# A change to a kernel

A Trainium2 kernel in Tile for eight cores. Each change is traced through the code before it is run; then its result is given, and at the end why.

## The inputs

From the reference program:

~~~python
kernel_name = 'mk_perceiver_d1_seqx_r8_e53472'
~~~

The reference program's inputs, by name, type and shape, before any split over the cores:

~~~text
x: bfloat16 [32, 64, 128]
ctx_1024: bfloat16 [32, 1601, 128]
L0_xattn_Wq: bfloat16 [128, 128]
L0_xattn_bq: bfloat16 [128]
L0_xattn_Wk: bfloat16 [128, 128]
L0_xattn_bk: bfloat16 [128]
L0_xattn_Wv: bfloat16 [128, 128]
L0_xattn_bv: bfloat16 [128]
L0_xattn_Wo: bfloat16 [128, 128]
L0_attn_w_qkv: bfloat16 [128, 384]
L0_attn_b_qkv: bfloat16 [384]
L0_attn_a_q: bfloat16 [8, 16]
L0_attn_b_q: bfloat16 [16, 8]
L0_attn_a_v: bfloat16 [8, 16]
L0_attn_b_v: bfloat16 [16, 8]
L0_attn_w_proj: bfloat16 [128, 128]
L0_attn_b_proj: bfloat16 [128]
L0_ffn_gate_w: bfloat16 [8, 128]
L0_ffn_w1: bfloat16 [8, 512, 128]
L0_ffn_w2: bfloat16 [8, 128, 512]
L0_ffn_w3: bfloat16 [8, 512, 128]
~~~

## The kernel

This version passes the check below.

~~~python
import concourse.bass as bass
from concourse import mybir
from concourse.kernels.custom_comms.mesh import tile_mesh_allgather_device
F32 = mybir.dt.float32
BF = mybir.dt.bfloat16
AF = mybir.ActivationFunctionType
ALU = mybir.AluOpType
AX = mybir.AxisListType
B, N, E, H, M = 4, 64, 128, 16, 1601
SCALE = 8 ** -0.5
SHIFT = -60.0
KAPQ, KAPK = 6.5, 8.0
GROUPS = ((0, 1), (2,), (3,))
SHARD = ("core_a", "core_b", "hbm")
def input_shard_spec():
    return {"x": (SHARD, None, None), "ctx_1024": (SHARD, None, None)}
def bc(ap, axis, n):
    return ap.unsqueeze(axis).broadcast_to([*ap.shape[:axis], n, *ap.shape[axis:]])
class K:
    def __init__(self, tc, ins, outs):
        self.tc, self.nc, self.ins, self.outs = tc, tc.nc, ins, outs
        self.uid = 0
    def sb(self, shape, dt, name, tag=None, bufs=None):
        kw = {}
        if bufs:
            kw["bufs"] = bufs
        return self.pool.tile(shape, dt, name=name, tag=tag or name, **kw)
    def pkv(self, shape, dt=F32):
        return self.psk.tile(shape, dt, name="pk", tag="pk")
    def pm(self, shape, dt=F32, g=0):
        if g == 2:
            return self.pss.tile(shape, dt, name="s", tag="s")
        return self.psm.tile(shape, dt, name="pm", tag="pm")
    def load(self):
        nc, ins = self.nc, self.ins
        nc.scalar.preload_act_table_set("exp_and_others")
        self.ctxT = [self.sb([128, M], BF, f"ctxT{b}") for b in range(B)]
        self.xin = self.sb([128, 2, E], BF, "xin")
        self.wnat = self.sb([128, 4, E], BF, "wnat")
        self.rowsA = self.sb([5, E], BF, "rowsA")
        self.rowsB = self.sb([12, E], BF, "rowsB")
        self.wqkv = self.sb([128, 384], BF, "wqkv")
        self.wproj = self.sb([128, E], BF, "wproj")
        self.bproj = self.sb([1, E], BF, "bproj")
        self.w1T = self.sb([128, 4096], BF, "w1T")
        self.w3T = self.sb([128, 4096], BF, "w3T")
        self.w2T = self.sb([128, 4, 1024], BF, "w2T")
        def ctx(b, lo, hi):
            nc.sync.dma_start_transpose(out=self.ctxT[b][:, lo:hi], in_=ins["ctx_1024"][b][lo:hi, :])
        def wl(q, i, k):
            q.dma_start(out=self.wnat[:, i, :], in_=ins["L0_xattn_" + k][:, :])
        nc.scalar.dma_start(out=self.xin[:], in_=ins["x"].rearrange("(g b) n d -> (b n) g d", b=2))
        ctx(0, 0, 512)
        self.xr = self.sb([64, 2, E], BF, "xr")
        wl(nc.scalar, 0, "Wk")
        wl(nc.scalar, 1, "Wq")
        wl(nc.scalar, 2, "Wv")
        ctx(0, 512, 1600)
        nc.sync.dma_start(out=self.rowsA[0:4, :], in_=ins["ctx_1024"][:, 1600, :])
        for b in range(1, B):
            ctx(b, 0, 1600)
        nc.sync.dma_start_transpose(out=self.w1T[:], in_=ins["L0_ffn_w1"].rearrange("e h d -> (e h) d"))
        nc.sync.dma_start_transpose(out=self.w3T[:], in_=ins["L0_ffn_w3"].rearrange("e h d -> (e h) d"))
        nc.sync.dma_start_transpose(out=self.w2T[:], in_=ins["L0_ffn_w2"].rearrange("e d h -> (e d) h"))
        self.consts0()
    def load2(self):
        nc, ins = self.nc, self.ins
        g = nc.gpsimd
        row = lambda n, lo, hi, at: g.dma_start(out=self.rowsB[at : at + (hi - lo) // 128, :], in_=ins[n][lo:hi].rearrange("(o d) -> o d", d=128))
        g.dma_start(out=self.xr[:], in_=ins["x"][2:4].rearrange("b n d -> n b d"))
        g.dma_start(out=self.wnat[:, 3, :], in_=ins["L0_xattn_Wo"][:, :])
        row("L0_xattn_bv", 0, 128, 0)
        row("L0_attn_b_qkv", 0, 384, 1)
        g.dma_start(out=self.rowsB[4:12, :], in_=ins["L0_ffn_gate_w"][:, :])
        g.dma_start(out=self.wqkv[:], in_=ins["L0_attn_w_qkv"][:, :])
        g.dma_start(out=self.wproj[:], in_=ins["L0_attn_w_proj"][:, :])
        g.dma_start(out=self.bproj[:], in_=ins["L0_attn_b_proj"].rearrange("(o d) -> o d", o=1))
        self.lora = {}
        for k in ("q", "v"):
            a = self.sb([8, 16], BF, "la" + k)
            b_ = self.sb([16, 8], BF, "lb" + k)
            g.dma_start(out=a[:], in_=ins["L0_attn_a_" + k][:, :])
            g.dma_start(out=b_[:], in_=ins["L0_attn_b_" + k][:, :])
            self.lora[k] = (a, b_)
    def consts0(self):
        g = self.nc.gpsimd
        g.dma_start(out=self.rowsA[4:5, :], in_=self.ins["L0_xattn_bq"].rearrange("(o d) -> o d", o=1))
        self.half = self.sb([128, 1], F32, "half")
        g.memset(self.half[:], -0.5)
        self.ident = self.sb([128, 128], BF, "ident")
        g.memset(self.ident[:], 0.0)
        g.affine_select(out=self.ident[:], in_=self.ident[:], pattern=[[-1, 128]], base=0, channel_multiplier=1, compare_op=ALU.not_equal, fill=1.0)
        m16 = self.sb([128, 16], BF, "m16")
        g.memset(m16[:], 1.0)
        g.affine_select(out=m16[:], in_=m16[:], pattern=[[-8, 16]], base=0, channel_multiplier=1, compare_op=ALU.is_ge, fill=0.0)
        g.affine_select(out=m16[:], in_=m16[:], pattern=[[8, 16]], base=7, channel_multiplier=-1, compare_op=ALU.is_ge, fill=0.0)
        self.m16 = m16
    def consts1(self):
        v = self.nc.vector
        self.vaug = [self.sb([128, 13, 8, 17], BF, f"vaug{b}") for b in range(B)]
        self.v2aug = [self.sb([128, 8, 17], BF, f"v2aug{b}") for b in range(3)]
        for t in self.vaug:
            v.memset(t[:, :, :, 16:17], 1.0)
        v.memset(self.v2aug[0][:, :, 16:17], 1.0)
        for t in self.v2aug[1:]:
            v.memset(t[:], 0.0)
            for i in range(2):
                v.memset(t[64 * i : 64 * i + 64, 4 * i : 4 * i + 4, 16:17], 1.0)
        self.ones = self.sb([1, 128], BF, "ones")
        v.memset(self.ones[:], 1.0)
    def masks(self):
        nc = self.nc
        m16 = self.m16
        self.mask8 = self.sb([128, 8], BF, "mask8")
        nc.vector.tensor_add(self.mask8[:], m16[:, 0:8], m16[:, 8:16])
        self.par = self.sb([128, 2], F32, "par")
        nc.vector.tensor_reduce(out=self.par[:], in_=m16[:].rearrange("p (a b) -> p b a", b=2), axis=AX.X, op=ALU.add)
    def prep_w(self, i):
        nc = self.nc
        ps = self.pm([128, E], BF)
        nc.tensor.transpose(ps[:], self.wnat[:, i, :], self.ident[:])
        nc.vector.tensor_copy(self.wT[:, i, :], ps[:])
    def prep_rows(self):
        nc = self.nc
        ps = self.pm([128, 5], BF)
        nc.tensor.transpose(ps[:], self.rowsA[:], self.ident[0:5, 0:5])
        self.colsA = self.sb([128, 5], BF, "colsA")
        nc.vector.tensor_copy(self.colsA[:], ps[:])
        self.bqf0 = self.sb([128, 1], F32, "bqf0")
        nc.vector.tensor_copy(self.bqf0[:], self.colsA[:, 4:5])
    def prep2(self):
        nc = self.nc
        self.prep_w(3)
        yield
        ps = self.pm([128, 12], BF)
        nc.tensor.transpose(ps[:], self.rowsB[:], self.ident[0:12, 0:12])
        self.cols = self.sb([128, 12], BF, "cols")
        nc.vector.tensor_copy(self.cols[:], ps[:])
        self.gateT = self.cols[:, 4:12]
        self.wo2 = self.sb([128, 2, E], BF, "wo2")
        self.wp2 = self.sb([128, 2, E], BF, "wp2")
        for hh in range(2):
            nc.vector.tensor_scalar(out=self.wo2[:, hh, :], in0=self.wT[:, 3, :], scalar1=self.par[:, hh : hh + 1], scalar2=None, op0=ALU.mult)
            nc.vector.tensor_scalar(out=self.wp2[:, hh, :], in0=self.wproj[:], scalar1=self.par[:, hh : hh + 1], scalar2=None, op0=ALU.mult)
        yield
        i8 = self.ident[0:8, 0:8]
        r8 = self.sb([8, 16, 8], BF, "r8")
        nc.vector.tensor_copy(r8[:], bc(i8, 1, 16))
        self.wqv = self.sb([128, 2, E], BF, "wqv")
        self.bqv = self.sb([128, 2], BF, "bqv")
        self.bqf = self.sb([128, 2], F32, "bqf")
        for i, k in enumerate(("q", "v")):
            a, b_ = self.lora[k]
            bt = self.sb([16, 16, 8], BF, "bt" + k)
            nc.vector.tensor_copy(bt[:], bc(b_[:], 1, 16))
            yield
            ps = self.pm([16, 128])
            nc.tensor.matmul(ps[:], a[:], r8[:].rearrange("p a b -> p (a b)"), start=True, stop=True)
            aT = self.sb([16, 128], BF, "aT" + k)
            nc.vector.tensor_scalar(out=aT[:], in0=ps[:], scalar1=2.0, scalar2=None, op0=ALU.mult)
            yield
            ps2 = self.pm([128, 128])
            nc.tensor.matmul(ps2[:], aT[:], bt[:].rearrange("p a b -> p (a b)"), start=True, stop=True)
            m = self.sb([128, 16, 8], F32, "bdf" + k)
            nc.vector.tensor_tensor(out=m[:], in0=ps2[:].rearrange("p (a b) -> p a b", b=8), in1=bc(self.m16[:], 2, 8), op=ALU.mult)
            mb = self.sb([128, 128], BF, "bdm" + k)
            nc.vector.tensor_add(mb[:], m[:].rearrange("p a b -> p (a b)"), self.ident[:])
            wsl = self.wqkv[:, 0:128] if k == "q" else self.wqkv[:, 256:384]
            yield
            ps3 = self.pm([128, 128], BF)
            nc.tensor.transpose(ps3[:], wsl, self.ident[:])
            wt = self.sb([128, 128], BF, "wt" + k)
            nc.vector.tensor_copy(wt[:], ps3[:])
            yield
            ps4 = self.pm([128, 130])
            nc.tensor.matmul(ps4[:, 0:128], wt[:], mb[:], start=True, stop=True)
            nc.tensor.matmul(ps4[:, 128:129], mb[:], self.cols[:, 1 + 2 * i : 2 + 2 * i], start=True, stop=True)
            nc.vector.tensor_copy(self.wqv[:, i, :], ps4[:, 0:128])
            nc.vector.tensor_copy(self.bqv[:, i : i + 1], ps4[:, 128:129])
            nc.vector.tensor_copy(self.bqf[:, i : i + 1], ps4[:, 128:129])
            yield
        ps = self.pm([128, 2, E])
        nc.tensor.matmul(ps[:, 0, :], self.cols[:, 0:1].broadcast_to([128, 128]), self.wT[:, 3, :], start=True, stop=True)
        nc.tensor.matmul(ps[:, 1, :], self.bqv[:, 1:2].broadcast_to([128, 128]), self.wproj[:], start=True, stop=False)
        nc.tensor.matmul(ps[:, 1, :], self.ones[:], self.bproj[:], start=False, stop=True)
        self.crow = self.sb([128, 2, E], F32, "crow")
        nc.vector.tensor_copy(self.crow[:], ps[:])
        xc0 = self.sb([128, E], F32, "xc0")
        nc.gpsimd.tensor_tensor(xc0[:], self.xin[:, 0, :], self.crow[:, 0, :], ALU.add)
        xcr = self.sb([64, 2, E], F32, "xcr")
        nc.gpsimd.tensor_tensor(xcr[:], self.xr[:], bc(self.crow[0:64, 0, :], 1, 2), ALU.add)
        self.xc = [xc0[:], xcr[:, 0, :], xcr[:, 1, :]]
        yield
    def layernorm(self, x, tag, g=0):
        nc = self.nc
        nt = x.shape[0]
        tag = f"{tag}{nt}"
        st = self.sb([nt, 6], F32, "st" + tag, bufs=2)
        mv = self.sb([nt, 2], F32, "mv" + tag, bufs=2)
        nc.vector.bn_stats(st[:], x)
        nc.vector.bn_aggr(mv[:], st[:])
        ve = self.sb([nt, 1], F32, "ve" + tag, bufs=2)
        nc.vector.tensor_scalar(out=ve[:], in0=mv[:, 1:2], scalar1=1e-5, scalar2=None, op0=ALU.add)
        rs = self.sb([nt, 1], F32, "rs" + tag, bufs=2)
        if tag[0] == "b" and g == 0:
            self.hold = self.last_pool.ins
        nc.gpsimd.tensor_tensor(rs[:], ve[:], self.half[:nt], ALU.pow)
        yield
        if tag[0] != "a":
            yield
        xn = self.sb([nt, E], BF, "xn" + tag, bufs=2)
        nc.vector.tensor_scalar(out=xn[:], in0=x, scalar1=mv[:, 0:1], scalar2=rs[:, 0:1], op0=ALU.subtract, op1=ALU.mult)
        yield
        ps = self.pm([128, nt], BF, g)
        nc.tensor.transpose(ps[:], xn[:], self.ident[:nt, :nt])
        t = self.sb([128, nt], BF, "tp" + tag, bufs=2)
        nc.vector.tensor_copy(t[:], ps[:])
        self.xnat = xn
        yield
        return t
    def clampq(self, qps, bias, tag):
        nc = self.nc
        qc = self.sb([128, 128], BF, "qc" + tag, bufs=2)
        nc.vector.tensor_scalar(out=qc[:], in0=qps, scalar1=bias, scalar2=KAPQ, op0=ALU.add, op1=ALU.min)
        nc.vector.tensor_scalar(out=qc[:], in0=qc[:], scalar1=-KAPQ, scalar2=None, op0=ALU.max)
        return qc
    def blockdiag(self, qc, bp, eng, tag, mask):
        nh = mask.shape[1]
        bd = self.sb([128, nh, 64], BF, f"bd{tag}{bp}", bufs=2)
        q = qc[:, bp * 64 : bp * 64 + 64]
        for h0 in range(0, nh, 8):
            self.last_pool = eng.tensor_tensor(out=bd[:, h0 : h0 + 8], in0=bc(q, 1, 8), in1=bc(mask[:, h0 : h0 + 8], 2, 64), op=ALU.mult)
        return bd
    def q_pair(self, g):
        nc = self.nc
        xnT = yield from self.layernorm(self.xin[:, g, :], "a")
        ps = self.pm([128, 128])
        nc.tensor.matmul(ps[:], self.wT[:, 1, :], xnT[:], start=True, stop=True)
        qc = self.clampq(ps[:], self.bqf0[:], "a")
        yield
        if g == 0:
            self.bds[0] = self.blockdiag(qc, 0, nc.vector, "a", self.mask8)
            yield
        else:
            self.bds[2] = self.blockdiag(qc, 0, nc.gpsimd, "a", self.mask8)
        self.bds[2 * g + 1] = self.blockdiag(qc, 1, nc.gpsimd, "a", self.mask8)
    def kmat(self, b, c0):
        lo, hi = c0 * 128, min(M, c0 * 128 + 512)
        ps = self.pkv([128, 512])
        self.nc.tensor.matmul(ps[:, : hi - lo], self.wT[:, 0, :], self.ctxT[b][:, lo:hi], start=True, stop=True)
        return ps
    def kevac(self, b, c0, ps):
        lo, hi = c0 * 128, min(M, c0 * 128 + 512)
        if b not in self.kt:
            self.kt[b] = self.sb([128, M], BF, f"kt{b}")
        self.nc.vector.tensor_scalar(out=self.kt[b][:, lo:hi], in0=ps[:, : hi - lo], scalar1=KAPK, scalar2=-KAPK, op0=ALU.min, op1=ALU.max)
    def kv(self, b):
        nc = self.nc
        for c0 in range(0, 13, 4):
            lo, hi = c0 * 128, min(M, c0 * 128 + 512)
            if c0 == 8:
                nc.vector.tensor_copy(self.ctxT[b][:, 1600:1601], self.colsA[:, b : b + 1])
            if b + c0 > 0:
                self.kevac(b, c0, self.kmat(b, c0))
                yield
            ps = self.pkv([128, 4, 8, 16])
            nch = min(4, 13 - c0)
            for j in range(nch):
                k0, k1 = (c0 + j) * 128, min(M, (c0 + j) * 128 + 128)
                nc.tensor.matmul(ps[: k1 - k0, j].rearrange("p a b -> p (a b)"), self.ctxT[b][:, k0:k1], self.wT[:, 2, :], start=True, stop=True)
            kp = 128 if nch == 4 else 65
            nc.vector.tensor_copy(self.vaug[b][:kp, c0 : c0 + nch, :, 0:16], ps[:kp, :nch])
            yield
    def scores(self, b, c):
        nc = self.nc
        k0, k1 = c * 128, min(M, c * 128 + 128)
        kp = k1 - k0
        bdf = self.bds[b][:].rearrange("p a n -> p (a n)")
        s = self.pss.tile([128, 1024], F32, name="s", tag="s")
        for i in range(2):
            nc.tensor.matmul(s[:kp, i * 512 : i * 512 + 512], self.kt[b][64 * i : 64 * i + 64, k0:k1], bdf[64 * i : 64 * i + 64, :], start=True, stop=True)
        return s, kp, (b, c)
    def exp(self, s, kp, _):
        p = self.sb([128, 1024], BF, "p", bufs=6)
        self.nc.scalar.activation(p[:kp, :], s[:kp, :], AF.Exp, scale=SCALE, bias=SHIFT)
        return p
    def av(self, b, c, kp, p):
        if c == 0:
            self.po[b] = self.pso.tile([128, 8, 32], F32, name="po", tag="po")
        po = self.po[b]
        v = self.vaug[b][:kp, c].rearrange("p a b -> p (a b)")
        for hp in range(8):
            n = min(32, 136 - 17 * hp)
            self.nc.tensor.matmul(po[:, hp, 0:n], p[:kp, hp * 128 : hp * 128 + 128], v[:, 17 * hp : 17 * hp + n], start=(c == 0 and hp == 0), stop=(c == 12 and hp == 7), skip_group_check=True)
    def normalise1(self, po, tag):
        nc = self.nc
        rd = self.sb([128, 8], F32, "rd" + tag, bufs=2)
        nc.vector.reciprocal(rd[:], po[:, :, 16])
        on = self.sb([128, 8, 16], BF, "on" + tag, bufs=2)
        nc.vector.tensor_tensor(out=on[:], in0=po[:, :, 0:16], in1=bc(rd[:], 2, 16), op=ALU.mult)
        return on
    def normalise2(self, on, tag, g=0):
        nc = self.nc
        ps = self.pkv([128, 128], BF) if tag == "x" else self.pm([128, 128], BF, g)
        nc.tensor.transpose(ps[:], on[:].rearrange("p a b -> p (a b)"), self.ident[:])
        t = self.sb([128, 128], BF, "ot" + tag, bufs=2)
        nc.vector.tensor_copy(t[:], ps[:])
        return t
    def project(self, ots, w2, g):
        ps = self.pm([64 * len(ots), 128], F32, g)
        for bp in range(len(ots)):
            for hh in range(2):
                self.nc.tensor.matmul(ps[64 * bp : 64 * bp + 64, :], ots[bp][:, hh * 64 : hh * 64 + 64], w2[:, hh, :], start=(hh == 0), stop=(hh == 1))
        return ps
    def self_scores(self, kc, bd):
        s = self.pss.tile([128, 1024], F32, name="s", tag="s")
        for i in range(2):
            for bp in range(len(bd)):
                o = s[64 * bp : 64 * bp + 64, i * 512 : i * 512 + 512] if len(bd) == 2 else s[64 * i : 64 * i + 64, 0:512]
                self.nc.tensor.matmul(o, kc[64 * i : 64 * i + 64, bp * 64 : bp * 64 + 64], bd[bp][64 * i : 64 * i + 64].rearrange("p a n -> p (a n)"), start=True, stop=True)
        return s
    def self_exp(self, s, nb):
        p = self.sb([128, 1024], BF, "p", bufs=6)
        n = 512 * nb
        self.last_exp = self.nc.scalar.activation(p[:, :n], s[:, :n], AF.Exp, scale=SCALE, bias=SHIFT)
        return p
    def tail(self, g):
        nc = self.nc
        bs = GROUPS[g]
        nb = len(bs)
        nt = 64 * nb
        def sb(shape, dt, name):
            return self.sb(shape, dt, f"{name}_{nt}", bufs=2)
        ps = self.project([self.ots[b] for b in bs], self.wo2, g)
        x1 = sb([nt, E], F32, "x1")
        nc.vector.tensor_add(x1[:], ps[:], self.xc[g])
        xnT = yield from self.layernorm(x1[:], "b", g)
        x1c = sb([nt, E], F32, "x1c")
        nc.gpsimd.tensor_tensor(x1c[:], x1[:], self.crow[:nt, 1, :], ALU.add)
        ps = self.pm([128, 3, 128], F32, g)
        nc.tensor.matmul(ps[:, 0, :nt], self.wqv[:, 0, :], xnT[:], start=True, stop=True)
        nc.tensor.matmul(ps[:, 1, :nt], self.wqkv[:, 128:256], xnT[:], start=True, stop=True)
        for i in range(2 // nb):
            vc = slice(64 * i, 64 * i + 64) if nb == 1 else slice(0, 128)
            nc.tensor.matmul(ps[64 * i : 64 * i + nt, 2, vc], xnT[:], self.wqv[:, 1, vc], start=True, stop=True)
        qc = sb([128, nt], BF, "qcb")
        nc.vector.tensor_scalar(out=qc[:], in0=ps[:, 0, :nt], scalar1=self.bqf[:, 0:1], scalar2=KAPQ, op0=ALU.add, op1=ALU.min)
        kc = sb([128, nt], BF, "kc")
        nc.vector.tensor_scalar(out=kc[:], in0=ps[:, 1, :nt], scalar1=KAPK, scalar2=-KAPK, op0=ALU.min, op1=ALU.max)
        bd = []
        for bp in range(nb):
            t = sb([128, 8, 64], BF, f"bdb{bp}")
            nc.vector.scalar_tensor_tensor(out=t[:], in0=bc(qc[:, bp * 64 : bp * 64 + 64], 1, 8), scalar=-KAPQ, in1=bc(self.mask8[:], 2, 64), op0=ALU.max, op1=ALU.mult)
            bd.append(t)
        va = self.v2aug[g]
        v = ps[:, 2, :].rearrange("p (a b) -> p a b", b=16)
        if nb == 2:
            nc.vector.tensor_copy(va[:, :, 0:16], v)
        else:
            for i in range(2):
                nc.vector.tensor_copy(va[64 * i : 64 * i + 64, 4 * i : 4 * i + 4, 0:16], v[64 * i : 64 * i + 64, 4 * i : 4 * i + 4])
        yield
        if self.in_main:
            yield
            self.extra = (kc, bd)
            while self.extra is not None:
                yield
            p = self.p2
            yield
        else:
            p = self.self_exp(self.self_scores(kc, bd), nb)
        ons = []
        for bp in range(nb):
            po = self.pm([128, 8, 17], F32, g)
            for hp in range(8):
                r, c = (slice(64 * bp, 64 * bp + 64), hp * 128) if nb == 2 else (slice(0, 128), hp % 4 * 128)
                nc.tensor.matmul(po[:, hp, :], p[r, c : c + 128], va[r, hp, :], start=(hp == 0), stop=(hp == 7), skip_group_check=True)
            ons.append(self.normalise1(po, "b"))
            yield
        ots = []
        for bp in range(nb):
            ots.append(self.normalise2(ons[bp], "b", g))
        yield
        ps = self.project(ots, self.wp2, g)
        x2 = sb([nt, E], F32, "x2")
        nc.vector.tensor_add(x2[:], ps[:], x1c[:])
        xT = yield from self.layernorm(x2[:], "c", g)
        xn = self.xnat
        ps = self.pm([nt, 8], F32, g)
        nc.tensor.matmul(ps[:], xT[:], self.gateT, start=True, stop=True)
        sc = sb([nt, 8], F32, "sc")
        nc.vector.tensor_copy(sc[:], ps[:])
        top = sb([nt, 8], F32, "top")
        nc.vector.max(top[:], sc[:])
        mid = sb([nt, 1], F32, "mid")
        nc.vector.tensor_scalar(out=mid[:], in0=top[:, 0:1], scalar1=top[:, 1:2], scalar2=-0.5, op0=ALU.add, op1=ALU.mult)
        yield
        ex = sb([nt, 8], F32, "ex")
        nc.scalar.activation(ex[:], sc[:], AF.Tanh, bias=mid[:, 0:1])
        em = sb([nt, 8], F32, "em")
        nc.vector.tensor_scalar(out=em[:], in0=sc[:], scalar1=top[:, 1:2], scalar2=0.5, op0=ALU.is_ge, op1=ALU.mult)
        yield
        cw = sb([nt, 8], BF, "cw")
        nc.vector.scalar_tensor_tensor(out=cw[:], in0=ex[:], scalar=1.0, in1=em[:], op0=ALU.add, op1=ALU.mult)
        dg = sb([nt, 8, nt], BF, "dg")
        (nc.vector if g == 2 else nc.gpsimd).tensor_tensor(out=dg[:], in0=bc(self.ident[:nt, :nt], 1, 8), in1=bc(cw[:], 2, nt), op=ALU.mult)
        yield
        if self.in_main:
            yield
            yield
        xw = self.sb([128, 8, nt], BF, f"xw{g}")
        per = 512 // nt
        for e in range(0, 8, per):
            ps = self.pm([128, 512], F32, g)
            nc.tensor.matmul(ps[:], xn[:], dg[:, e : e + per].rearrange("p a b -> p (a b)"), start=True, stop=True)
            dst = xw[:, e : e + per].rearrange("p a b -> p (a b)")
            if self.in_main:
                nc.vector.tensor_copy(dst, ps[:])
            else:
                nc.scalar.copy(dst, ps[:])
            yield
        self.moe_in[g] = (x2, xT, xw)
    def moe(self, g):
        nc = self.nc
        nt = 64 * len(GROUPS[g])
        n = 512 if g == 2 else 256
        x2, xT, xw = self.moe_in[g]
        cols = [(e, c) for e in range(8) for c in range(4)]
        per = n // nt
        py = self.pm([nt, 128]) if g == 2 else self.pso.tile([nt, 128], F32, name="po", tag="po")
        for at in range(0, 32, per):
            part = cols[at : at + per]
            tl = self.pss.tile([128, 2, 512], F32, name="s", tag="s") if g == 2 else self.pkv([128, 2, 256])
            for k in range(2):
                for j, (e, c) in enumerate(part):
                    w = (self.w1T, self.w3T)[k][:, e * 512 + c * 128 : e * 512 + c * 128 + 128]
                    nc.tensor.matmul(tl[:, k, j * nt : j * nt + nt], w, xT[:] if k == 0 else xw[:, e, :], start=True, stop=True)
            u = self.sb([128, n], BF, f"u{n}", bufs=4)
            h = self.sb([128, n], BF, f"h{n}", bufs=6)
            i = nc.scalar.activation(u[:], tl[:, 0, :], AF.Silu)
            self.tc.add_manual_dep(i.ins, self.last_exp.ins.name, mybir.DependencyInfo(mybir.DependencyClass.NoSync, mybir.DependencyReason.DATA), reason="silu's table follows exp's")
            nc.vector.tensor_tensor(out=h[:], in0=u[:], in1=tl[:, 1, :], op=ALU.mult)
            for j, (e, c) in enumerate(part):
                nc.tensor.matmul(py[:], h[:, j * nt : j * nt + nt], self.w2T[:, c, e * 128 : e * 128 + 128], start=(at + j == 0), stop=(at + j == 31), skip_group_check=True)
        nc.vector.tensor_add(self.res[g][:], py[:], x2[:])
    def finish_batch(self, b):
        on = self.normalise1(self.po[b], "x")
        yield
        self.ots[b] = self.normalise2(on, "x")
        self.done.add(b)
        yield
    def run(self):
        tc, nc = self.tc, self.nc
        with tc.sbuf_pool(name="sb", bufs=1) as self.pool, tc.psum_pool(name="pss", bufs=2) as self.pss, tc.psum_pool(name="pso", bufs=1) as self.pso, tc.psum_pool(name="psk", bufs=2) as self.psk, tc.psum_pool(name="psm", bufs=1) as self.psm:
            nts = [64 * len(bs) for bs in GROUPS]
            self.res = [self.sb([n, E], BF, f"res{g}") for g, n in enumerate(nts)]
            every = [self.sb([n, 8, E], BF, f"every{g}") for g, n in enumerate(nts)]
            self.in_main = True
            self.wT = self.sb([128, 4, E], BF, "wT")
            self.kt, self.po, self.ots, self.bds, self.moe_in, self.acc = {}, {}, {}, {}, {}, {}
            with tc.manual_schedule():
                self.body()
            tc.hold_ready_signals([list(range(8))], self.hold)
            self.end()
            out = self.outs[0].rearrange("(r b) n d -> r b n d", b=B)
            for g, bs in enumerate(GROUPS):
                tile_mesh_allgather_device(tc, every[g][:], self.res[g][:], "R p f -> S p R f", replica_groups=[list(range(8))])
                nc.sync.dma_start(out=out[:, bs[0] : bs[-1] + 1].rearrange("r b n d -> (b n) r d"), in_=every[g][:])
    def body(self):
        self.load()
        self.consts1()
        self.masks()
        q0 = self.q_pair(0)
        next(q0)
        self.load2()
        self.prep_w(0)
        kvg = (x for b in range(B) for x in self.kv(b))
        kvn = 1
        kps = self.kmat(0, 0)
        next(q0)
        self.kevac(0, 0, kps)
        self.prep_w(1)
        next(q0)
        self.prep_rows()
        next(q0)
        next(q0)
        self.prep_w(2)
        self.done = set()
        self.xrun = False
        def fillers():
            for _ in q0:
                yield
            yield
            yield from self.q_pair(1)
            yield from self.prep2()
            while 1 not in self.done:
                yield
            yield from self.tail(0)
        def fillers1():
            while 2 not in self.done:
                yield
            while self.extra:
                yield
            yield from self.tail(1)
        fg, fg1 = fillers(), fillers1()
        self.extra = None
        chunks = [(b, c) for b in range(B) for c in range(13)]
        s = self.scores(*chunks[0])
        pend = []
        urgent = None
        t = 0
        while s is not None:
            if s[2] is None:
                self.p2 = self.self_exp(s[0], s[1])
            else:
                p = self.exp(*s)
            if s[2] is None:
                self.extra, self.xrun = None, False
            else:
                pend.append((*s[2], s[1], p))
            if self.extra and not self.xrun:
                self.xrun = True
                s = (self.self_scores(*self.extra), len(self.extra[1]), None)
            else:
                t += 1
                s = self.scores(*chunks[t]) if t < len(chunks) else None
            next(fg, None)
            next(fg1, None)
            n = 0
            while len(pend) > 1 and n < 2 and not (urgent and pend[0][1] == 0):
                a = pend.pop(0)
                self.av(*a)
                n += 1
                if a[1] == 12:
                    urgent = self.finish_batch(a[0])
                    next(urgent)
                    break
            else:
                if urgent:
                    next(urgent)
                    urgent = None
            if kvn < min(32, (t + 5) * 8 / 13):
                next(kvg)
                kvn += 1
        for a in pend:
            self.av(*a)
        if self.extra:
            self.p2 = self.self_exp(self.self_scores(*self.extra), len(self.extra[1]))
            self.extra = None
        self.in_main = False
        self.fgs = (fg, fg1)
    def end(self):
        for _ in self.finish_batch(3):
            pass
        for f in (self.tail(2), *self.fgs):
            for _ in f:
                pass
        for g in range(3):
            self.moe(g)
def kernel(tc, ins, outs):
    K(tc, ins, outs).run()
~~~

## The check

Each version is built for the chip and then run in the instruction-level simulator with its race detector on. The run must end, and the outputs must be finite and agree with the reference within bounds. A version can fail by a data race, a semaphore race, a deadlock, NaN or inf, wrong values, a read of memory that it has not written, or a refusal by the build. The simulator fills memory that was never written with NaN and refuses most reads of bytes that still belong to an earlier tile. Tile gives a tile its slot at its first write; tiles of one tag take their slots in the order in which the code first writes them, while other ready work may be reordered; a deadlock over slots is found when the kernel is built.

## Change 1, to the kernel above

~~~diff
--- before.py
+++ after.py
@@ -10,7 +10,8 @@
 SCALE = 8 ** -0.5
 SHIFT = -60.0
 KAPQ, KAPK = 6.5, 8.0
-GROUPS = ((0, 1), (2,), (3,))
+GROUPS = ((0, 1), (2, 3))
+LAST = len(GROUPS) - 1
 SHARD = ("core_a", "core_b", "hbm")
 def input_shard_spec():
     return {"x": (SHARD, None, None), "ctx_1024": (SHARD, None, None)}
@@ -28,7 +29,7 @@
     def pkv(self, shape, dt=F32):
         return self.psk.tile(shape, dt, name="pk", tag="pk")
     def pm(self, shape, dt=F32, g=0):
-        if g == 2:
+        if g == LAST:
             return self.pss.tile(shape, dt, name="s", tag="s")
         return self.psm.tile(shape, dt, name="pm", tag="pm")
     def load(self):
@@ -51,7 +52,6 @@
             q.dma_start(out=self.wnat[:, i, :], in_=ins["L0_xattn_" + k][:, :])
         nc.scalar.dma_start(out=self.xin[:], in_=ins["x"].rearrange("(g b) n d -> (b n) g d", b=2))
         ctx(0, 0, 512)
-        self.xr = self.sb([64, 2, E], BF, "xr")
         wl(nc.scalar, 0, "Wk")
         wl(nc.scalar, 1, "Wq")
         wl(nc.scalar, 2, "Wv")
@@ -67,7 +67,6 @@
         nc, ins = self.nc, self.ins
         g = nc.gpsimd
         row = lambda n, lo, hi, at: g.dma_start(out=self.rowsB[at : at + (hi - lo) // 128, :], in_=ins[n][lo:hi].rearrange("(o d) -> o d", d=128))
-        g.dma_start(out=self.xr[:], in_=ins["x"][2:4].rearrange("b n d -> n b d"))
         g.dma_start(out=self.wnat[:, 3, :], in_=ins["L0_xattn_Wo"][:, :])
         row("L0_xattn_bv", 0, 128, 0)
         row("L0_attn_b_qkv", 0, 384, 1)
@@ -185,11 +184,9 @@
         nc.tensor.matmul(ps[:, 1, :], self.ones[:], self.bproj[:], start=False, stop=True)
         self.crow = self.sb([128, 2, E], F32, "crow")
         nc.vector.tensor_copy(self.crow[:], ps[:])
-        xc0 = self.sb([128, E], F32, "xc0")
-        nc.gpsimd.tensor_tensor(xc0[:], self.xin[:, 0, :], self.crow[:, 0, :], ALU.add)
-        xcr = self.sb([64, 2, E], F32, "xcr")
-        nc.gpsimd.tensor_tensor(xcr[:], self.xr[:], bc(self.crow[0:64, 0, :], 1, 2), ALU.add)
-        self.xc = [xc0[:], xcr[:, 0, :], xcr[:, 1, :]]
+        xc = self.sb([128, 2, E], F32, "xc")
+        nc.gpsimd.tensor_tensor(xc[:], self.xin[:], bc(self.crow[:, 0, :], 1, 2), ALU.add)
+        self.xc = [xc[:, g, :] for g in range(2)]
         yield
     def layernorm(self, x, tag, g=0):
         nc = self.nc
@@ -403,7 +400,7 @@
         cw = sb([nt, 8], BF, "cw")
         nc.vector.scalar_tensor_tensor(out=cw[:], in0=ex[:], scalar=1.0, in1=em[:], op0=ALU.add, op1=ALU.mult)
         dg = sb([nt, 8, nt], BF, "dg")
-        (nc.vector if g == 2 else nc.gpsimd).tensor_tensor(out=dg[:], in0=bc(self.ident[:nt, :nt], 1, 8), in1=bc(cw[:], 2, nt), op=ALU.mult)
+        (nc.vector if g == LAST else nc.gpsimd).tensor_tensor(out=dg[:], in0=bc(self.ident[:nt, :nt], 1, 8), in1=bc(cw[:], 2, nt), op=ALU.mult)
         yield
         if self.in_main:
             yield
@@ -423,14 +420,14 @@
     def moe(self, g):
         nc = self.nc
         nt = 64 * len(GROUPS[g])
-        n = 512 if g == 2 else 256
+        n = 512 if g == LAST else 256
         x2, xT, xw = self.moe_in[g]
         cols = [(e, c) for e in range(8) for c in range(4)]
         per = n // nt
-        py = self.pm([nt, 128]) if g == 2 else self.pso.tile([nt, 128], F32, name="po", tag="po")
+        py = self.pm([nt, 128]) if g == LAST else self.pso.tile([nt, 128], F32, name="po", tag="po")
         for at in range(0, 32, per):
             part = cols[at : at + per]
-            tl = self.pss.tile([128, 2, 512], F32, name="s", tag="s") if g == 2 else self.pkv([128, 2, 256])
+            tl = self.pss.tile([128, 2, 512], F32, name="s", tag="s") if g == LAST else self.pkv([128, 2, 256])
             for k in range(2):
                 for j, (e, c) in enumerate(part):
                     w = (self.w1T, self.w3T)[k][:, e * 512 + c * 128 : e * 512 + c * 128 + 128]
@@ -496,13 +493,7 @@
             while 1 not in self.done:
                 yield
             yield from self.tail(0)
-        def fillers1():
-            while 2 not in self.done:
-                yield
-            while self.extra:
-                yield
-            yield from self.tail(1)
-        fg, fg1 = fillers(), fillers1()
+        fg = fillers()
         self.extra = None
         chunks = [(b, c) for b in range(B) for c in range(13)]
         s = self.scores(*chunks[0])
@@ -525,7 +516,6 @@
                 t += 1
                 s = self.scores(*chunks[t]) if t < len(chunks) else None
             next(fg, None)
-            next(fg1, None)
             n = 0
             while len(pend) > 1 and n < 2 and not (urgent and pend[0][1] == 0):
                 a = pend.pop(0)
@@ -548,14 +538,14 @@
             self.p2 = self.self_exp(self.self_scores(*self.extra), len(self.extra[1]))
             self.extra = None
         self.in_main = False
-        self.fgs = (fg, fg1)
+        self.fgs = (fg,)
     def end(self):
         for _ in self.finish_batch(3):
             pass
-        for f in (self.tail(2), *self.fgs):
+        for f in (self.tail(LAST), *self.fgs):
             for _ in f:
                 pass
-        for g in range(3):
+        for g in range(len(GROUPS)):
             self.moe(g)
 def kernel(tc, ins, outs):
     K(tc, ins, outs).run()
~~~

### Trace

**Step 1. The diff in order, without judgement.**
- `GROUPS = ((0, 1), (2, 3))`, `LAST = 1`: two groups of 128 rows in place of one of 128 and two of 64.
- `pm`: the PSUM tag `s` is chosen for `g == LAST`, which is now 1.
- `load`/`load2`: the tile `xr` and its DMA go.
- `prep2`: `xc0`, `xcr` become one `xc` of `[128, 2, E]` F32, written on GpSimd from `xin` and `crow`.
- `tail`: the engine for `dg` is chosen by `g == LAST`.
- `moe`: `n`, `py`, `tl` are chosen by `g == LAST`.
- `body`: `fillers1`, `fg1` and `next(fg1, None)` go; `self.fgs = (fg,)`.
- `end`: `self.tail(LAST)`, then `fgs`, then `moe` over two groups.
- Not in the diff: `consts1`, which fills `v2aug`, and the `nb` branches inside `tail`.

**Step 2. Removed `xr`, new `xc`.** Does any reader of `xr`, `xc0` or `xcr` remain? Only the deleted lines read them. `xin` is loaded by `ins["x"].rearrange("(g b) n d -> (b n) g d", b=2)`, so `xin[:, 1, :]` holds batch 2 on partitions 0..63 and batch 3 on 64..127. The new add has operands `[128, 2, 128]`, `[128, 2, 128]` by broadcast, and an F32 SBUF output, all in SBUF, so GpSimd is legal. `crow` is copied from PSUM by VectorE before it. `self.xc[1]` is `[128, 128]`, the shape of `ps` from `project` with two `ots`. This place is sound.

**Step 3. PSUM.** The pools are `pss` 2 x `[128, 1024]` F32 = 4 banks, `pso` 1, `psk` 2, `psm` 1, in all 8. No tile grew past that: `pm([128, 3, 128], F32, 1)` is 1536 bytes and `tl` for LAST is 4 KiB in a slot of 4 KiB. In `tail(1)` the `s` tiles go one after another: project, transpose, qkv, scores, po for bp 0, po for bp 1, then the two transposes of `normalise2`, project, transpose, gate scores and two for `xw`. Each is consumed by VectorE or ScalarE code traced before the slot is needed two tiles later, so two slots suffice. In `moe(1)`, `py` is in `psm`, and `tl` alternates in `pss`; `py` is not under the tag `s`, so no cycle arises.

**Step 4. SBUF tags with `bufs=2`.** Groups 0 and 1 now share the `_128` tags. `x2_128`, `tpc128` and `xnc128` are first written once per tail, so two writes meet two slots; both `x2` and `xT` live to `moe` without a third claimant. `bdb0_128` and `bdb1_128` also get two writes each. `otx` has four writes in two slots: `ots[2]` needs the release of `ots[0]`, whose reader is `project` in `tail(0)`, traced after `1 in self.done` and long before batch 2 ends. `ots[2]` and `ots[3]` then hold both slots until `tail(1)`. No deadlock is seen.

**Step 5. The filler loop without `fg1`.** Does anything still wait on the removed generator? `self.extra` is set only by `tail` while `in_main`, now only from `tail(0)`, and cleared by the main loop or the line after it. `self.hold` is set for `g == 0`, still inside the body. `tail(1)` runs in `end` with `in_main` False and takes `p = self.self_exp(self.self_scores(kc, bd), nb)`, which sets `last_exp` before the `Silu` dependencies are added. The order of code closes this.

**Step 6. `tail(1)` with `nb == 2`.** `nt = 128`, `range(2 // nb)` is one trip, `vc = slice(0, 128)`, so `ps[0:128, 2, :]` is filled whole. `self_scores` takes the `len(bd) == 2` arm: batch bp sits on partitions 64·bp..64·bp+63, columns i·512 for i = 0, 1. Each partition half thus carries 1024 columns, all 8 values of `hp`. `self_exp` covers `n = 1024`. All bytes of `p` read later are written.

**Step 7. `v2aug[1]`: who writes column 16 under the new layout?** The writers are
`v.memset(self.v2aug[0][:, :, 16:17], 1.0)` for index 0 only, and for `self.v2aug[1:]`
`v.memset(t[:], 0.0)` followed by `v.memset(t[64 * i : 64 * i + 64, 4 * i : 4 * i + 4, 16:17], 1.0)`.
For index 1 this gives, with i = 0, ones on partitions 0..63 for hp 0..3; with i = 1, ones on partitions 64..127 for hp 4..7. Partitions 0..63 for hp 4..7 and partitions 64..127 for hp 0..3 hold 0.0 in column 16.
That is the layout of one batch split over two partition halves. Does the two-batch branch fill the rest? `nc.vector.tensor_copy(va[:, :, 0:16], v)` writes columns 0..15 only. Nothing else writes `v2aug`.

**Step 8. The consequence, with numbers.** In the `nb == 2` arm, `r, c = (slice(64 * bp, 64 * bp + 64), hp * 128)`.
- bp = 0, hp = 0: `va[0:64, 0, 16]` is ones, so `po[:, 0, 16]` is the sum of exponentials.
- bp = 0, hp = 4: `va[0:64, 4, 16]` is all 0.0, so `po[:, 4, 16]` is exactly 0; the same for hp 5..7.
- bp = 1, hp = 0..3: `va[64:128, hp, 16]` is 0.0, so the sums are 0; hp = 4..7 are right.

The first matmul has `start=(hp == 0)`, which clears the bank's written-bits. The Trainium skill's PSUM page states that a later matmul without that flag overwrites where the bit is clear, so hp = 4 writes a true zero, not stale data.
`normalise1` then runs `nc.vector.reciprocal(rd[:], po[:, :, 16])`: 1/0 is inf on all 128 partitions for four columns. The multiply of `po[:, :, 0:16]`, small but nonzero numerators, by inf gives ±inf (NaN where a numerator is 0).

**Step 9. Does the inf reach an output?** `normalise2` transposes `on`, `project` multiplies by `wp2`, which `par` zeroes on half its rows; inf times 0 is NaN. `x2` for batches 2 and 3 takes it, and `res[1]` with it. No mask removes it.

**Step 10. The remaining places.** `dg` on VectorE for g = 1 has SBUF operands only. `moe(1)`: per = 512 // 128 = 4, eight trips, `stop` at at + j = 31. `moe(0)`: per = 2, sixteen trips. The output slice `bs[0] : bs[-1] + 1` for `(2, 3)` gives 128 rows, matching `every1`. `v2aug[2]` is written and never read, which harms no value.

**Step 11. Weighing.** The build meets no illegal operand, space shortage or slot cycle in the printed lines. The zero denominators are certain on every schedule, since the constants that cause them are fixed. The forecast is a run that reaches the reciprocal in `tail(1)` and produces inf there, then NaN in the rows of batches 2 and 3.

Verdict before the run: it produces NaN or inf (chance of passing: 3 in 100).

### Result

The version produced NaN or inf.

~~~text
concourse.bass_interp.WorkerFailure: Worker process crashed during simulation: 1 (exit code 1), 2 (exit code 1), 3 (exit code 1), 4 (exit code 1), 5 (exit code 1), 6 (exit code 1), 7 (exit code 1), 8 (exit code 1)
Worker 1 raised bass_rust.NonfiniteError: rdb_1354 has 8192 nonfinite elements, 50%
(The other workers' errors are in this exception's `raised`, and on stderr.)
~~~

## Trying a fix

Step 7 found it: `v2aug[1]` keeps the split-batch ones. `rdb_1354` is the `rd` of `normalise1` in `tail(1)`; read through `bc(rd[:], 2, 16)`, its four inf columns count 128 * 4 * 16 = 8192 elements, 50% of 16384. Column 16 must be ones on all partitions and heads.

~~~diff
--- before.py
+++ after.py
@@ -98,12 +98,9 @@
         v = self.nc.vector
         self.vaug = [self.sb([128, 13, 8, 17], BF, f"vaug{b}") for b in range(B)]
-        self.v2aug = [self.sb([128, 8, 17], BF, f"v2aug{b}") for b in range(3)]
+        self.v2aug = [self.sb([128, 8, 17], BF, f"v2aug{g}") for g in range(len(GROUPS))]
         for t in self.vaug:
             v.memset(t[:, :, :, 16:17], 1.0)
-        v.memset(self.v2aug[0][:, :, 16:17], 1.0)
-        for t in self.v2aug[1:]:
-            v.memset(t[:], 0.0)
-            for i in range(2):
-                v.memset(t[64 * i : 64 * i + 64, 4 * i : 4 * i + 4, 16:17], 1.0)
+        for t in self.v2aug:
+            v.memset(t[:, :, 16:17], 1.0)
         self.ones = self.sb([1, 128], BF, "ones")
         v.memset(self.ones[:], 1.0)
~~~

Both groups have `nb == 2`, so both `v2aug` tiles get ones in column 16, and `tensor_copy` fills columns 0..15 before the matmuls read them. Every denominator is then a sum of 64 exponentials. The patch adds no tile and drops the unused third one. The remaining risk is a fault later in `tail(1)` or `moe(1)` that the inf hid; group 0 already uses most of these branches, so it is small. Chance of passing: 92 in 100.

The patched version passed the check.

The pass confirms that the layout of ones was the fault and that nothing behind the inf fails this check; the patched version was not run on a chip. The patch cures the fault, adds no order and keeps the regrouping. It gives up the split layout that the `nb == 1` arms of `tail` read: a group of one batch would again need the zero fill, and ones for `hp` 0..3 on partitions 0..63 and for `hp` 4..7 on partitions 64..127.

## Why change 1 failed

The rule comes from the code: in the `nb == 2` branch, `po[:, :, 16]` is a softmax denominator only if column 16 of `va` is 1.0 for all eight values of `hp` on the partitions that each batch reads.

Before the change, groups 1 and 2 had one batch each, read with `hp % 4 * 128` over all 128 partitions, and the split ones fitted that read.

A chip run of the failing version would be harmed too (not run): the same memsets give zero denominators.

The trace in hindsight. Step 7 decided it: it followed the writers of column 16 and found the one-batch layout of ones under the two-batch branch. Step 8 carried it to the right place, the denominators in `tail(1)`. The counts of steps 3 and 10 hold on recounting: 8 PSUM banks, 1536 bytes, eight and sixteen trips. The patched version keeps the rest of change 1, so its pass also settles the doubts about slots, `otx` and the removed `fg1`. Step 9, the spread of inf to `res[1]`, was not observed, since the simulator stopped at the read of `rd`. The trace named no second fault, and none showed.

To carry over. When a regrouping sends a tile index through a different branch, check that constants set up elsewhere by that index, such as a ones column used as a softmax denominator, have the layout the new branch reads.
